# A change to a kernel

A Trainium2 kernel in raw Bass. Each change is traced through the code before it is run; then its result is given, and at the end why.

## The inputs

The reference program's inputs, by name, type and shape:

~~~text
L0_attn_hidden_states: float32 [2, 512, 512]
L0_attn_in_proj_w: float32 [18560, 512]
L0_attn_conv_w: float32 [10240, 1, 4]
L0_attn_conv_b: float32 [10240]
L0_attn_dt_bias: float32 [128]
L0_attn_D: float32 [128]
L0_attn_norm_w: float32 [8192]
L0_attn_out_proj_w: float32 [512, 8192]
L0_ffn_W_q: int32 [512, 512]
L0_ffn_scales: float32 [512, 8]
L0_ffn_zeros: float32 [512, 8]
L0_ffn_mask: int32 [512, 512]
L0_ffn_scale2: float32 [512, 1]
L0_ffn_bias: float32 [512]
L1_attn_Wq: float32 [4096, 512]
L1_attn_Wk: float32 [1024, 512]
L1_attn_Wv: float32 [1024, 512]
L1_attn_Wo: float32 [512, 4096]
L1_ffn_gate_wq: int32 [1376, 512]
L1_ffn_up_wq: int32 [1376, 512]
L1_ffn_down_wq: int32 [512, 1376]
L1_ffn_gate_scale: float32 [1376]
L1_ffn_up_scale: float32 [1376]
L1_ffn_down_scale: float32 [512]
~~~

## The kernel

This version passes the check below. Parts that the changes do not touch are left out, as marked.

~~~python
# ... lines 1 to 3 stand in the diff
from concourse import mybir
F32 = mybir.dt.float32
F16 = mybir.dt.float16
BF16 = mybir.dt.bfloat16
I32 = mybir.dt.int32
ALU = mybir.AluOpType
ACT = mybir.ActivationFunctionType
AX = mybir.AxisListType
P = 128
HS = 512
KT = HS // P
NB = 2
T = 512
TOK = NB * T
TT = TOK // P
CH = T // P
NG = 8
GC = 1024
HPG = 16
HD = 64
NHEAD = NG * HPG
XT = GC // P
# ... lines 26 to 31 stand in the diff
    return words.bitcast(F16)[..., 0::2]
class Core:
    def __init__(self, nc, ctx):
        self.nc, self.ctx = nc, ctx
    def sb(self, name, shape, dt=F32, ctx=None):
        return (ctx or self.ctx).enter_context(self.nc.sbuf_tensor(name, shape, dt))
    def sem(self, name):
        return self.ctx.enter_context(self.nc.semaphore(name))
def product(nc, out, lhs, rhs, first, last, skip=False):
    nc.tensor.matmul(out, lhs[0], rhs[0], start=first, stop=False, skip_group_check=skip)
    nc.tensor.matmul(out, lhs[0], rhs[1], start=False, stop=False, skip_group_check=skip)
    return nc.tensor.matmul(out, lhs[1], rhs[0], start=False, stop=last, skip_group_check=skip)
Tile = namedtuple("Tile", "n g b i u")
LAST_TILE = NG * NB * XT - 1
def tile_at(g, m):
    if isinstance(g, int) and not 0 <= 16 * g + m <= LAST_TILE:
        return None
    gg, mm = g + m // 16, m % 16
    return Tile(g * 16 + m, gg, mm // 8, mm % 8, gg * 2 + mm // 8)
# ... lines 51 to 64 left out
USE_SS, USE_B, USE_C, USE_CB, USE_BT = 0, 4, 7, 9, 11
USE_X_LAST = [1, 2, 3, 4, 5]
CONVS_BACK = [1, None, 2, 2, 2, 2, 1, 1]
def ring_bank(b, use):
    return (b + use) % 2
def x_use(s):
    return (USE_X_LAST if is_last_unit(s) else USE_X)[s.i]
def wait(eng, sem, value):
    if not (isinstance(value, int) and value <= 0):
        eng.wait_ge(sem, value)
class Scan:
    def __init__(self, k, io, aw, ctx):
        self.k, self.nc, self.io = k, k.nc, io
        def sb(name, shape, dt=F32):
            return k.sb(name, shape, dt, ctx)
# ... lines 80 to 83 left out
        self.wo_lo = [sb(f"wolo{i}", [P, HS], F16) for i in range(XT)]
        self.taps = sb("taps", [P, NG, NB, CT, 5])
# ... lines 86 to 89 left out
        self.cst, self.dtt, self.wdec, self.cd = (sb(n, [P, TT, NG, HPG]) for n in ("cst", "dtt", "wdec", "cd"))
        self.xc = [sb(f"xc{i}", [P, T]) for i in range(4)]
# ... lines 92 to 95 left out
        S = k.sem
# ... lines 97 to 132 left out
    def split(self, w, sem):
        self.nc.gpsimd.tensor_tensor(rest(w), w, lead(w), ALU.subtract).then_inc(sem, 1)
# ... lines 135 to 143 left out
    def split_wo(self, pool, g, i):
        pool.wait_ge(self.w_in[i], g * 48 + 48)
        w = self.wo[i % 2][:]
        self.nc.gpsimd.tensor_tensor(self.wo_lo[i][:], w, lead(w), ALU.subtract).then_inc(self.wo_ok, 1)
    def lead_wo(self, act, g, i):
        act.wait_ge(self.w_in[i], g * 48 + 48)
        self.nc.scalar.copy(self.wo_hi[i][:], lead(self.wo[i % 2][:])).then_inc(self.wo_lead, 1)
    def project(self, w, b, bank, sem):
        k, x = self.k, slice(b * T, (b + 1) * T)
        for kt in range(KT):
            mm = product(self.nc, k.bank[bank][:, :], (lead(w[:, kt]), rest(w[:, kt])), (k.xhi[:, kt, x], k.xlo[:, kt, x]),
                         kt == 0, kt == KT - 1)
        mm.then_inc(sem, 1)
    def tap(self, act, q, bank, dst, g, b, j):
        act.wait_ge(self.xp_ready, q + 1)
        self.nc.scalar.activation(dst[:], self.k.bank[bank][:, :], ACT.Identity, scale=self.taps[:, bass.ds(g, 1), b, j, 3:4].squeeze(1),
                                  bias=self.taps[:, bass.ds(g, 1), b, j, 4:5].squeeze(1)).then_inc(self.tap_done, 1)
# ... lines 161 to 163 left out
    def conv(self, dve, q, bank, dst, g, b, j, d):
# ... lines 165 to 168 left out
        self.nc.vector.scalar_tensor_tensor(
            out=dst[:, d:T], in0=self.k.bank[bank][:, 0:T - d], scalar=self.taps[:, bass.ds(g, 1), b, j, 3 - d:4 - d].squeeze(1),
            in1=dst[:, d:T], op0=ALU.mult, op1=ALU.add).then_inc(self.conv_step, 1)
def setup(k, io, sc):
    nc = k.nc
    with ExitStack() as tmp:
        hidT = k.sb("hidT", [P, KT, TOK], F32, tmp)
        wdt = k.sb("wdt", [P, KT, P], F32, tmp)
        col = k.sb("dt_cols", [P, 2], F32, tmp)
        raw = k.sb("dt_raw", [P, TOK], F32, tmp)
        t1 = k.sb("dt_t1", [P, TOK], F32, tmp)
        dt = k.sb("dt", [P, TOK], F32, tmp)
        cs = k.sb("cs", [P, TOK], F32, tmp)
        keep = k.sb("keep", [P, TOK], F32, tmp)
# ... lines 183 to 188 stand in the diff
        hi_ok, lo_ok, dtp = k.sem("su_hi"), k.sem("su_lo"), k.sem("su_dtproj")
        a, v, g = k.sem("su_act"), k.sem("su_dve"), k.sem("su_pool")
        rows = k.sem("su_rows")
        tr, ev = k.sem("su_tr"), k.sem("su_ev")
        consts = k.sem("su_consts")
        tables = [(t, j) for t in range(4) for j in range(TT // 4)]
        first = [(0, 0, sc.xcB), (1, 1, sc.xcC[0]), (2, 0, sc.xc[0]), (3, 1, sc.xc[1]), (4, 0, sc.xc[2])]
        with nc.Block() as block:
            @block.sync
            def _(sp):
# ... lines 199 to 202 left out
                for dst, name in ((sc.taps, "conv"), (k.ident, "ident"), (sc.tri, "tri"), (sc.D, "D"), (sc.nw, "norm")):
# ... lines 204 to 211 left out
                sp.dma_start(io["cs_rows"].rearrange("g h t -> (g h) t"), cs[:]).then_inc(rows, 16)
                sp.wait_ge(a, 3)
                sp.dma_start(io["ecs_rows"].rearrange("g h t -> (g h) t"), ecsT[:]).then_inc(rows, 16)
# ... lines 215 to 223 left out
            def _(pe):
# ... lines 225 to 236 left out
                    if q >= 2:
                        pe.wait_ge(sc.conv_step, 3 * (q - 2) + 3)
                    sc.project(sc.wx[tile], 0, bank, sc.xp_ready)
                def turn_tables(uses):
                    for n in uses:
                        t, j = tables[n]
# ... lines 243 to 249 stand in the diff
                            pe.wait_ge(g, TT)
                        if n >= 4:
                            pe.wait_ge(ev, n - 3)
                        for i in range(4):
                            out, c = k.bank[4 + n % 4][:, i * P:(i + 1) * P], 4 * j + i
                            if t == 3:
                                mm = nc.tensor.matmul(out, sc.ones[:], cdd[:, c], start=True, stop=True)
                            else:
                                mm = nc.tensor.transpose(out, (cs, dt, wdecT)[t][:, c * P:(c + 1) * P], k.ident[:])
# ... lines 259 to 267 left out
            def _(act):
                for kt in range(KT):
                    act.wait_ge(hid_in[kt], 16)
                    nc.scalar.copy(k.xhi[:, kt], hidT[:, kt]).then_inc(hi_ok, 1)
                act.wait_ge(v, 3)
                nc.scalar.activation(t1[:], t1[:], ACT.Exp).then_inc(a, 1)
                act.wait_ge(a, 1)
# ... lines 275 to 281 stand in the diff
                                                bias=cs[:, (c + 1) * P - 1:(c + 1) * P])
                last.then_inc(a, 1)
                nc.scalar.activation(cdT[:], cs[:, P - 1::P], ACT.Exp).then_inc(a, 1)
# ... lines 285 to 292 stand in the diff
                    if q < 4:
                        evacuate(2 * q)
                        evacuate(2 * q + 1)
                    if q:
                        sc.silu(act, q - 1, first[q - 1][2])
                sc.silu(act, 4, first[4][2])
            @block.vector
            def _(dve):
# ... lines 301 to 306 stand in the diff
                    dve.wait_ge(hi_ok, kt + 1)
                    nc.vector.tensor_tensor(k.xlo[:, kt], hidT[:, kt], k.xhi[:, kt], ALU.subtract).then_inc(lo_ok, 1)
                for b in range(NB):
                    dve.wait_ge(dtp, b + 1)
                    dve.wait_ge(dt_in, 16 * 2)
                    last = nc.vector.tensor_scalar(raw[:, b * T:(b + 1) * T], k.bank[4 + b][:, 0:T], col[:, 0:1], None, ALU.add)
# ... lines 313 to 319 left out
                nc.vector.scalar_tensor_tensor(out=dt[:], in0=raw[:], scalar=0.0, in1=t1[:],
                                               op0=ALU.max, op1=ALU.add).then_inc(v, 1)
                dve.wait_ge(v, 5)
                nc.vector.tensor_scalar(dt[:], dt[:], 0.001, None, ALU.max).then_inc(v, 1)
                dve.wait_ge(v, 6)
                nc.vector.tensor_scalar(dt[:], dt[:], 100.0, None, ALU.min).then_inc(v, 1)
# ... lines 326 to 332 stand in the diff
                for q, (tile, bank, dst) in enumerate(first):
                    for d in range(1, 4):
                        sc.conv(dve, q, bank, dst, 0, 0, tile, d)
            @block.gpsimd
            def _(pool):
# ... lines 338 to 349 left out
class Linear:
    def __init__(self, k, io, sc, free, ctx):
# ... lines 352 to 360 left out
        self.mean16 = k.sb("mean16", [P, P], F16, ctx)
        self.sc_ones = sc.ones
        S = k.sem
# ... lines 364 to 382 left out
    def make_bias(self, pool):
        pool.wait_ge(self.b_in, 16)
        self.nc.gpsimd.tensor_tensor(rest(self.b), self.b, lead(self.b), ALU.subtract).then_inc(self.b_ok, 1)
    def make_a(self, pool, kt):
# ... lines 387 to 390 left out
        self.nc.gpsimd.tensor_tensor(w, q, w, ALU.subtract).then_inc(self.made, 1)
        pool.wait_ge(self.made, 6 * kt + 2)
        self.nc.gpsimd.tensor_tensor(w, w, self.s[kt], ALU.mult).then_inc(self.made, 1)
    def make_b(self, pool, kt):
# ... lines 395 to 403 left out
        self.nc.gpsimd.tensor_tensor(rest(w), w, lead(w), ALU.subtract).then_inc(self.split, 1)
    def ones(self, act):
        self.nc.scalar.activation(self.mean16[:], self.sc_ones[:], ACT.Copy, scale=1.0 / P).then_inc(self.ones_ok, 1)
    def multiply(self, pe, t, bank, tokens):
        k, x, b = self.k, slice(t * P, (t + 1) * P), t // CH
        pe.wait_ge(self.norms[b].lo, tokens)
# ... lines 410 to 414 left out
        for kt in range(KT):
# ... lines 416 to 418 left out
            mm = product(self.nc, bank[:, :], (k.xhi[:, kt, x], k.xlo[:, kt, x]), (lead(w), rest(w)), False, kt == KT - 1)
# ... lines 420 to 424 left out
        dve.wait_ge(self.added[b], t % CH + 1)
def mixer(k, io, sc, aw):
    nc = k.nc
    with ExitStack() as tmp:
        def sb(name, shape, dt=F32):
# ... lines 430 to 436 stand in the diff
        yhi = [sb(f"yhi{i}", [P, T], F16) for i in range(2)]
        ylo = [sb(f"ylo{i}", [P, T], F16) for i in range(2)]
# ... lines 439 to 445 stand in the diff
        S = k.sem
# ... lines 447 to 452 stand in the diff
        cs_done, xw_done, acc_done, rstd_done = S("cs_done"), S("xw_done"), S("acc_done"), S("rstd_done")
        Y, W, OUT = k.bank[2], k.bank[3], k.bank[4:8]
        def slots(eng, first, slot):
            first()
            slot(0, 0)
# ... lines 458 to 464 left out
        def of_heads(table, t, c0, c1):
            return (table[:, CH * t.b + c0:CH * t.b + c1, bass.ds(t.g, 1), 2 * t.i:2 * t.i + 2].squeeze(2)
                    .unsqueeze(3).to_broadcast([P, c1 - c0, 2, HD]))
        def by_head(x):
            return x.rearrange("p c (h d) -> p c h d", d=HD)
        def chan(table, t):
            return table[:, bass.ds(t.g, 1), t.b, t.i:t.i + 1].squeeze(1)
        def bank_SS(units, b):
            return Y if isinstance(units, int) and units == NG * NB else k.bank[ring_bank(b, USE_SS)]
        def next_unit(s):
            return None if is_last_unit(s) else Tile(s.u * 8 + 8, s.g + s.b, 1 - s.b, 0, s.u + 1)
        with nc.Block() as block:
# ... lines 477 to 554 left out
                        sc.load_wo(sp, s.g, mm + 1)
                    if mm == 15 and more:
                        sc.load_wo(sp, s.g + 1, 0)
                slots(sp, first, slot)
            @block.tensor
            def _(pe):
                def scan(t):
                    pe.wait_ge(m_done, t.n + 1)
                    pe.wait_ge(cs_done, t.n + 1)
                    pe.wait_ge(gz_done, t.n + 1)
                    for c in range(CH):
                        cols = slice(c * P, (c + 1) * P)
                        for h in range(2):
                            r = slice(h * HD, (h + 1) * HD)
                            mm = nc.tensor.matmul(Y[r, cols], xt[t.i % 2][:, c, r], E[t.i % 4][:, h, c], start=True, stop=c == 0,
                                                  skip_group_check=True)
                        for h in range(2 if c else 0):
                            r = slice(h * HD, (h + 1) * HD)
                            mm = nc.tensor.matmul(Y[r, cols], st[t.i % 2][:, c - 1, r], sc.ecs[t.i % 4][:, h, (c - 1) * P:c * P],
# ... lines 574 to 583 stand in the diff
                    pe.wait_ge(sc.xc_done, conv_of_tile(g, m) + 1)
                    wait(pe, s_step, 3 * t.n)
                    for c in range(CH):
                        mm = nc.tensor.transpose(W[:, c * P:(c + 1) * P], sc.xc[t.i % 4][:, c * P:(c + 1) * P], k.ident[:])
                    mm.then_inc(xt_ready, 1)
                def gate(t):
                    pe.wait_ge(sc.wz_ok, t.g * XT + (t.i + 1))
                    wait(pe, y_done, t.n)
                    sc.project(sc.wz[t.i], t.b, 2, z_ready)
                def output(t, half):
# ... lines 594 to 600 left out
                    for c in (2 * half, 2 * half + 1):
                        x = slice(c * P, (c + 1) * P)
                        mm = product(nc, OUT[c][:, :], (yhi[t.i % 2][:, x], ylo[t.i % 2][:, x]), (sc.wo_hi[t.i][:], sc.wo_lo[t.i][:]),
                                     t.i == 0, t.i == XT - 1, skip=True)
                    mm.then_inc(out_half, 1)
                def products_CB(t):
                    pe.wait_ge(sc.xc_done, conv_of_C(t) + 1)
                    bank = k.bank[ring_bank(1 - t.b, USE_CB)]
# ... lines 609 to 612 left out
                def turn_B(t):
                    pe.wait_ge(cbm_done, t.u + 1)
                    bank = k.bank[ring_bank(1 - t.b, USE_BT)]
# ... lines 616 to 624 left out
                def first():
# ... lines 626 to 628 left out
                    gate(t)
                    turn_B(t)
                    states(t)
# ... lines 632 to 638 left out
                def tail(s):
# ... lines 640 to 642 left out
                    if s.i == 6:
                        pe.wait_ge(sc.conv_step, 3 * (conv_of_tile(NG - 1, 15)) + 3)
                        norms[0].turn(pe, 1, k.bank[0], 1)
                        pe.wait_ge(norms[0].lo, 1)
                        norms[0].turn(pe, 2, k.bank[1], 2)
                    if s.i == 7:
                        pe.wait_ge(norms[0].lo, 2)
                        norms[0].turn(pe, 3, k.bank[0], 3)
                        lin.multiply(pe, 0, k.bank[1], 3)
# ... lines 652 to 661 stand in the diff
                        free_bank(s)
                        pe.wait_ge(sc.wx_ok, t.g * CT + (t.i + 3))
# ... lines 664 to 673 stand in the diff
                        pe.wait_ge(sc.wx_ok, nu.g * CT + 1)
                        sc.project(sc.wx[0], nu.b, ring_bank(s.b, USE_B), sc.xp_ready)
                    if nu and s.i == 4:
                        pe.wait_ge(sc.conv_step, 3 * (conv_of_slot(s, "C") - 2) + 3)
                        pe.wait_ge(sc.wx_ok, nu.g * CT + 2)
                        sc.project(sc.wx[1], nu.b, ring_bank(s.b, USE_C), sc.xp_ready)
# ... lines 680 to 682 left out
                    if nu and s.i == 5:
                        products_CB(nu)
                    if nu and s.i == 6:
                        turn_B(nu)
                slots(pe, first, slot)
                n0, n1 = norms
# ... lines 689 to 692 left out
                pe.wait_ge(s_step, 3 * LAST_TILE + 3)
                lin.multiply(pe, 2, W, 4)
# ... lines 695 to 702 left out
                n1.turn(pe, 4, OUT[0], 0)
                n1.turn(pe, 5, OUT[1], 1)
                lin.multiply(pe, 4, OUT[0], 1)
                n1.turn(pe, 6, OUT[2], 2)
                n1.turn(pe, 7, OUT[3], 3)
                lin.multiply(pe, 5, OUT[1], 2)
                pe.wait_ge(lin.added[0], 3)
                n0.turn(pe, 2, W, 6)
# ... lines 711 to 714 left out
                for t in range(CH):
                    n1.turn(pe, CH + t, OUT[t], CH + t)
            @block.scalar
            def _(act):
                def decays(t):
                    act.wait_ge(sc.csr_in[t.i % 2], (t.g * 8 + (t.b * 4 + t.i // 2 + 1)) * 16)
                    for h in range(2):
                        for c in range(CH):
                            ins = nc.scalar.activation(E[t.i % 4][:, h, c], sc.csr[t.i % 2][:, h, c * P:(c + 1) * P], ACT.Relu,
                                                       scale=-1.0, bias=head(sc.cst, t, c, h))
                    ins.then_inc(clip_done, 1)
                def exps(t):
                    act.wait_ge(clip_done, t.n + 1)
                    nc.scalar.activation(E[t.i % 4][:], E[t.i % 4][:], ACT.Exp, scale=-1.0).then_inc(exp_done, 1)
                def square(t):
                    act.wait_ge(yg_done, t.n + 1)
                    if t.i:
                        act.wait_ge(acc_done, t.n)
                    nc.scalar.activation((sq if t.i else acc[t.b])[:], u[t.i % 2][:], ACT.Square).then_inc(sq_done, 1)
                def leading(t):
                    nc.scalar.activation(yhi[t.i % 2][:], u[t.i % 2][:], ACT.Copy, scale=chan(sc.nw, t)).then_inc(hi_done, 1)
# ... lines 736 to 753 stand in the diff
                                exps(tile_at(g, m + d))
                    square(s)
                    leading(s)
                    if m % 16 < XT:
                        sc.lead_wo(act, s.g, m % 16)
                    t, nu = tile_at(g, m + 3), next_unit(s)
                    if t:
                        q = conv_of_slot(s, "x")
                        wait(act, y_done, s.n)
                        sc.tap(act, q, ring_bank(s.b, x_use(s)), sc.xc[t.i % 4], t.g, t.b, 2 + t.i)
                        decays(t)
                    if tile_at(g, m + 1):
                        gate(tile_at(g, m + 1))
                    if t:
                        sc.silu(act, q, sc.xc[t.i % 4])
                    if nu and s.i == 2:
                        act.wait_ge(bt_ready, s.u + 1)
                        sc.tap(act, conv_of_slot(s, "B"), ring_bank(s.b, USE_B), sc.xcB, nu.g, nu.b, 0)
                        sc.silu(act, conv_of_slot(s, "B"), sc.xcB)
                    if nu and s.i == 4:
                        sc.tap(act, conv_of_slot(s, "C"), ring_bank(s.b, USE_C), sc.xcC[nu.b], nu.g, nu.b, 1)
                        sc.silu(act, conv_of_slot(s, "C"), sc.xcC[nu.b])
                    if nu and s.i == 6:
                        turned_B(nu, ring_bank(s.b, USE_BT))
                    if is_last_unit(s):
                        tail(s)
                n0, n1 = norms
# ... lines 781 to 802 left out
                n1.normalise(act, 4, 0)
                n1.normalise(act, 5, 1)
                n1.leading(act, 4, OUT[0], 0)
                n1.leading(act, 5, OUT[1], 1)
                n1.normalise(act, 6, 2)
                n1.normalise(act, 7, 3)
                n1.leading(act, 6, OUT[2], 2)
                n1.leading(act, 7, OUT[3], 3)
                n0.normalise(act, 2, 6)
                n0.leading(act, 2, W, 6)
                n0.normalise(act, 3, 7)
                n0.leading(act, 3, k.bank[1], 7)
                for t in range(CH + 1):
                    if t < CH:
                        n1.normalise(act, CH + t, CH + t)
                    if t:
                        n1.leading(act, CH + t - 1, OUT[t - 1], CH + t - 1)
            @block.vector
            def _(dve):
# ... lines 822 to 827 left out
                def state(t, c):
                    if c == 0:
                        dve.wait_ge(st_ready, t.n + 1)
                        nc.vector.tensor_copy(st[t.i % 2][:, 0], W[:, 0:P]).then_inc(s_step, 1)
                        return
                    dve.wait_ge(s_step, 3 * t.n + c)
                    for h in range(2):
                        r = slice(h * HD, (h + 1) * HD)
                        mm = nc.vector.scalar_tensor_tensor(
                            out=st[t.i % 2][:, c, r], in0=st[t.i % 2][:, c - 1, r], scalar=head(sc.cd, t, c, h),
                            in1=W[:, c * P + h * HD:c * P + (h + 1) * HD], op0=ALU.mult, op1=ALU.add)
                    mm.then_inc(s_step, 1)
                def turned_x(t):
# ... lines 841 to 846 stand in the diff
                                            sc.tri[:].unsqueeze(1).to_broadcast([P, CH, P]), ALU.mult).then_inc(cbm_done, 1)
                def mean_square(units, b):
                    dve.wait_ge(ss_ready, units)
                    nc.vector.tensor_scalar(ms[:], bank_SS(units, b)[:, 0:CH], SPREAD ** 2 / GC, EPS * SPREAD ** 2,
                                            ALU.mult, ALU.add).then_inc(ms_done, 1)
# ... lines 852 to 859 left out
                    dve.wait_ge(out_half, units * 16 - (1 - half))
                    for c in (2 * half, 2 * half + 1):
                        add_chunk(b, c)
                def first():
                    dve.sem_inc(ms_done, 1)
# ... lines 865 to 870 stand in the diff
                    turned_x(tile_at(0, 1))
                def slot(g, m):
                    s, n1, n2, n3 = (tile_at(g, m + d) for d in range(4))
                    nu = next_unit(s)
                    ended = s.i == 0 and not (isinstance(s.u, int) and s.u == 0)
# ... lines 876 to 893 stand in the diff
                        for d in range(1, 4):
                            sc.conv(dve, q, bank, dst, t.g, t.b, j, d)
                            if d < 3 and behind[d - 1]:
                                behind[d - 1]()
                    def remainder():
# ... lines 899 to 914 stand in the diff
                    if is_last_unit(s):
                        tail(s)
                n0, n1 = norms
                def tail(s):
                    if 1 <= s.i <= 4:
                        dve.wait_ge(evac_done, 4 * (NG * NB - 1) + s.i)
                        n0.moments(dve, s.i - 1, s.i - 1)
                    if s.i == 5:
                        n0.remainder(dve, 0, k.bank[1], 0)
                    if s.i == 6:
                        n0.remainder(dve, 1, k.bank[0], 1)
                        n0.remainder(dve, 2, k.bank[1], 2)
                    if s.i == 7:
                        n0.remainder(dve, 3, k.bank[0], 3)
                def last_chunk(c):
                    add_chunk(1, c)
                    dve.wait_ge(evac_done, 4 * NG * NB + (c + 1))
                    n1.moments(dve, CH + c, c)
# ... lines 933 to 943 left out
                n0.remainder(dve, 0, k.bank[0], 4)
                n1.remainder(dve, 4, OUT[0], 0)
                last_chunk(3)
                n1.remainder(dve, 5, OUT[1], 1)
                n0.remainder(dve, 1, Y, 5)
                add_linear(n0, 2, W)
                n1.remainder(dve, 6, OUT[2], 2)
                add_linear(n0, 3, k.bank[1])
                n1.remainder(dve, 7, OUT[3], 3)
                add_linear(n1, 4, OUT[0])
                n0.remainder(dve, 2, W, 6)
                add_linear(n1, 5, OUT[1])
                n0.remainder(dve, 3, k.bank[1], 7)
                add_linear(n1, 6, OUT[2])
                n1.remainder(dve, 4, OUT[0], 4)
                add_linear(n1, 7, OUT[3])
                for t in range(1, CH):
                    n1.remainder(dve, CH + t, OUT[t], CH + t)
            @block.gpsimd
            def _(pool):
                def decayed_C(t):
                    pool.wait_ge(sc.ecs_in[t.i % 2], (t.g * 8 + (t.b * 4 + t.i // 2 + 1)) * 16)
                    pool.wait_ge(sc.xc_done, conv_of_C(t) + 1)
                    e = sc.ecs[t.i % 4]
                    nc.gpsimd.tensor_tensor(e[:], e[:], sc.xcC[t.b][:, P:T].unsqueeze(1).to_broadcast([P, 2, T - P]),
# ... lines 969 to 976 stand in the diff
                        return
                    pool.wait_ge(sq_done, t.n + 1)
                    wait(pool, acc_done, t.n)
                    nc.gpsimd.tensor_tensor(acc[t.b][:], acc[t.b][:], sq[:], ALU.add).then_inc(acc_done, 1)
                def root(units):
                    pool.wait_ge(ms_done, units + 1)
                    nc.gpsimd.tensor_tensor(rstd[:], ms[:], k.mhalf[:].to_broadcast([P, CH]), ALU.pow).then_inc(rstd_done, 1)
# ... lines 984 to 994 stand in the diff
                    accumulate(s)
                    if s.i == 0 and not (isinstance(s.u, int) and s.u == 0):
                        root(s.u)
                    if more:
                        if mm == 4:
# ... lines 1000 to 1012 left out
                n0, n1 = norms
# ... lines 1014 to 1041 left out
                for c in range(CH):
                    n1.scale_and_shift(pool, CH + c, c)
                n0.scale_and_shift(pool, 2, 6)
                n0.scale_and_shift(pool, 3, 7)
                for c in range(CH):
                    n1.scale_and_shift(pool, CH + c, CH + c)
class LayerNorm:
    def __init__(self, k, name):
# ... lines 1050 to 1054 left out
        S = k.sem
        self.stats_done, self.aggr_done, self.var_eps = S(name + "stats_done"), S(name + "aggr_done"), S(name + "var_eps")
        self.rstd_done, self.shift_done, self.normed = S(name + "rstd"), S(name + "shift"), S(name + "normed")
        self.turned, self.hi, self.lo = S(name + "turned"), S(name + "hi"), S(name + "lo")
# ... lines 1059 to 1066 left out
    def remainder(self, dve, t, bank, e):
        dve.wait_ge(self.turned, e + 1)
        dve.wait_ge(self.hi, e + 1)
        s = slice(t * P, (t + 1) * P)
        self.nc.vector.tensor_tensor(self.k.xlo[:, :, s], bank[:, :].rearrange("p (i t) -> p i t", t=P),
                                     self.k.xhi[:, :, s], ALU.subtract).then_inc(self.lo, 1)
# ... lines 1073 to 1082 left out
    def normalise(self, act, t, e):
        act.wait_ge(self.shift_done, e + 1)
        self.nc.scalar.activation(self.k.resid[:, t], self.k.resid[:, t], ACT.Identity, scale=self.rstd[:, e % TT:e % TT + 1],
                                  bias=self.shift[:, e % TT:e % TT + 1]).then_inc(self.normed, 1)
    def leading(self, act, t, bank, e):
        act.wait_ge(self.turned, e + 1)
        self.nc.scalar.copy(self.k.xhi[:, :, t * P:(t + 1) * P],
                            bank[:, :].rearrange("p (i t) -> p i t", t=P)).then_inc(self.hi, 1)
# ... lines 1091 to 1096 left out
def layernorm(k, ln):
    nc, N = k.nc, THIRD_NORM
    with nc.Block() as block:
        @block.vector
        def _(dve):
            for t in range(TT + 3):
                if t < TT:
                    ln.statistics(t, N + t)
                if t >= 3:
                    ln.remainder(dve, t - 3, k.bank[t - 3], N + t - 3)
# ... lines 1107 to 1130 left out
P_SCALE = 1024.0
class AttentionWeights:
    def __init__(self, k, io, ctx):
        self.k, self.nc, self.io = k, k.nc, io
        def sb(name, shape, dt=F32):
            return k.sb(name, shape, dt, ctx)
# ... lines 1137 to 1139 left out
        S = k.sem
# ... lines 1141 to 1143 left out
        def sb(name, shape):
            return self.k.sb(name, shape, F32, ctx)
# ... lines 1146 to 1160 left out
    def cast_tables(self, act):
        act.wait_ge(self.tabs_in, 48)
        self.nc.scalar.copy(self.mask16[:], self.mask[:]).then_inc(self.cast, 1)
        self.nc.scalar.copy(self.ident16[:], self.k.ident[:]).then_inc(self.cast, 1)
    def split(self, s, i):
        w = self.wkv[s][:] if i == 0 else (self.wq if i < 3 else self.wo)[s][:, 0:2] if i % 2 else (self.wq if i < 3 else self.wo)[s][:, 2:4]
        self.nc.gpsimd.tensor_tensor(rest(w), w, lead(w), ALU.subtract).then_inc(self.w_ok, 1)
# ... lines 1168 to 1178 left out
def attention(k, io, aw):
    nc = k.nc
    with ExitStack() as tmp:
        def sb(name, shape, dt=F32):
            return k.sb(name, shape, dt, tmp)
# ... lines 1184 to 1192 left out
        qhi, qlo = ([sb(f"q{n}{i}", [P, T], F16) for i in range(4)] for n in ("hi", "lo"))
        khi, klo = ([sb(f"k{n}{i}", [P, T], F16) for i in range(NB)] for n in ("hi", "lo"))
        vhi, vlo = ([sb(f"v{n}{i}", [P, CH, P], F16) for i in range(NB)] for n in ("hi", "lo"))
        pthi, ptlo = sb("pthi", [P, 1280], F16), sb("ptlo", [P, 1280], F16)
        ohi, olo = ([sb(f"o{n}{i}", [P, QH, T], F16) for i in range(NB)] for n in ("hi", "lo"))
# ... lines 1198 to 1201 left out
        S = k.sem
# ... lines 1203 to 1242 left out
        with nc.Block() as block:
# ... lines 1244 to 1258 left out
            def _(pe):
                def project(kind, bank, s, b, h):
                    x = slice(b * T, (b + 1) * T)
                    if kind in "qk":
                        for kt in range(KT):
                            w = wq[s][:, kt, h * P:(h + 1) * P] if kind == "q" else wkv[s][:, kt, 0:P]
                            mm = product(nc, k.bank[bank][:, :], (lead(w), rest(w)), (k.xhi[:, kt, x], k.xlo[:, kt, x]),
                                         kt == 0, kt == KT - 1)
                    else:
                        for t in range(CH):
                            x = slice(b * T + t * P, b * T + (t + 1) * P)
                            for kt in range(KT):
                                w = wkv[s][:, kt, P:2 * P]
                                mm = product(nc, k.bank[bank][:, t * P:(t + 1) * P], (k.xhi[:, kt, x], k.xlo[:, kt, x]),
                                             (lead(w), rest(w)), kt == 0, kt == KT - 1)
                    mm.then_inc(proj_ready, 1)
                def scores(n, g, b, h, first=False):
# ... lines 1276 to 1279 left out
                    for i in (3, 2, 0, 1):
# ... lines 1281 to 1283 left out
                        product(nc, out, (qhi[h % 4][:, q], qlo[h % 4][:, q]), (khi[b][:, ks], klo[b][:, ks]), True, False)
# ... lines 1285 to 1297 left out
                def attend(n, g, b):
                    pe.wait_ge(pv_free, n + 1)
                    for j in range(CH):
# ... lines 1301 to 1304 left out
                        mm = product(nc, k.bank[7][:, j * P:T], (vhi[b][:, j], vlo[b][:, j]), (pthi[:, ps], ptlo[:, ps]),
                                     j == 0, j == CH - 1)
                    mm.then_inc(pv_ready, 1)
                def output(b, bank, s, t):
                    for h in range(QH):
                        x = slice(t * P, (t + 1) * P)
                        w = wo[s][:, h]
                        mm = product(nc, k.bank[bank][:, :], (ohi[b][:, h, x], olo[b][:, h, x]), (lead(w), rest(w)),
# ... lines 1313 to 1357 left out
            def _(act):
                def exps(n, h):
                    act.wait_ge(nmax_done, n + 1)
                    for i in (3, 2, 0, 1):
                        bank, at = S_AT[i]
                        ins = nc.scalar.activation(pr[h % 2][:, P_OFF[i]:P_OFF[i] + (i + 1) * P], k.bank[bank][:, at:at + (i + 1) * P],
                                                   ACT.Exp, bias=nmx[h % 2][:, i:i + 1], scale=SCALE,
                                                   accum_out=sums[h % 2][:, i:i + 1])
                    ins.then_inc(exp_done, 1)
                def normalise(n, h):
                    act.wait_ge(exp_done, n + 1)
                    act.wait_ge(rsum_done, n + 1)
                    for i in range(CH):
                        s = slice(P_OFF[i], P_OFF[i] + (i + 1) * P)
                        ins = nc.scalar.activation(pr[h % 2][:, s], pr[h % 2][:, s], ACT.Copy, scale=rsum[h % 2][:, i:i + 1])
                    ins.then_inc(norm_done, 1)
                def leading_q(n, h):
                    act.wait_ge(q_ok, n + 1)
                    nc.scalar.copy(qhi[h % 4][:], qT[h % 2][:]).then_inc(q_hi, 1)
                def leading_k(u, b):
                    act.wait_ge(k_ok, u + 1)
                    nc.scalar.copy(khi[b][:], kT[:]).then_inc(kv_hi, 1)
                def leading_v(u, b):
                    act.wait_ge(v_ok, u + 1)
                    nc.scalar.copy(vhi[b][:], v[:]).then_inc(kv_hi, 1)
# ... lines 1383 to 1390 left out
                def body(g, s, p):
                    for b in range(NB):
                        for h in range(QH):
                            n = item(g, b, h)
                            for u, (bank, at, size) in enumerate(EVAC):
# ... lines 1396 to 1398 left out
                                nc.scalar.copy(pthi[:, at:at + size], k.bank[bank][:, 0:size]).then_inc(pt_hi, 1)
# ... lines 1400 to 1405 left out
                            nc.scalar.activation(ohi[b][:, h], k.bank[7][:, :], ACT.Copy,
                                                 scale=1.0 / P_SCALE).then_inc(ohi_done, 1)
# ... lines 1408 to 1411 left out
            def _(dve):
# ... lines 1413 to 1419 left out
                def serve(kind, ahead, bank, n, u, b, h):
# ... lines 1421 to 1425 left out
                    elif kind == "k":
# ... lines 1427 to 1444 left out
                def rest_of_p(n, u):
                    bank, at, size = EVAC[u]
                    dve.wait_ge(pt_hi, 3 * n + u + 1)
                    nc.vector.tensor_tensor(ptlo[:, at:at + size], k.bank[bank][:, 0:size], pthi[:, at:at + size],
                                            ALU.subtract).then_inc(pt_lo, 1)
# ... lines 1450 to 1466 left out
                def body(g, s, p):
                    for b in range(NB):
                        for h in range(QH):
# ... lines 1470 to 1475 left out
                            for i, (kind, what) in enumerate(uses):
# ... lines 1477 to 1480 left out
                                elif kind != "o":
# ... lines 1482 to 1486 left out
                            nc.vector.scalar_tensor_tensor(out=olo[b][:, h], in0=k.bank[7][:, :], scalar=1.0 / P_SCALE,
                                                           in1=ohi[b][:, h], op0=ALU.mult,
                                                           op1=ALU.subtract).then_inc(pv_free, 1)
# ... lines 1490 to 1497 left out
            def _(pool):
# ... lines 1499 to 1504 left out
                def rest_of_q(n, h):
                    pool.wait_ge(q_hi, n + 1)
                    nc.gpsimd.tensor_tensor(qlo[h % 4][:], qT[h % 2][:], qhi[h % 4][:], ALU.subtract).then_inc(q_lo, 1)
                def rest_of_k(u, b):
                    pool.wait_ge(kv_hi, 2 * u + 1)
                    nc.gpsimd.tensor_tensor(klo[b][:], kT[:], khi[b][:], ALU.subtract).then_inc(kv_lo, 1)
                def rest_of_v(u, b):
                    pool.wait_ge(kv_hi, 2 * u + 2)
                    nc.gpsimd.tensor_tensor(vlo[b][:], v[:], vhi[b][:], ALU.subtract).then_inc(kv_lo, 1)
# ... lines 1514 to 1573 left out
def swiglu(k, out):
    nc = k.nc
    with ExitStack() as tmp:
        def sb(name, shape, dt=F32):
            return k.sb(name, shape, dt, tmp)
        hg, sc = sb("half_gs", [P, IT]), sb("gu_scale", [P, IT])
        th = [sb(f"th{i}", [P, T]) for i in range(2)]
        h = [sb(f"h{i}", [P, T]) for i in range(2)]
        hhi = [sb(f"hhi{i}", [P, T], F16) for i in range(2)]
        hlo = [sb(f"hlo{i}", [P, T], F16) for i in range(2)]
        add = [sb(f"down{i}", [P, HS]) for i in range(2)]
        ln = k.norms[0]
        S = k.sem
# ... lines 1587 to 1601 left out
        with nc.Block() as block:
# ... lines 1603 to 1658 left out
            def _(act):
                act.wait_ge(scales, 4)
                def body(n, b, i, parity, rows, first, last):
                    q = par(b, parity)
                    act.wait_ge(g_ready, n + 1)
                    nc.scalar.activation(th[q][0:rows], k.bank[q][0:rows, :], ACT.Tanh,
                                         scale=hg[0:rows, bass.ds(i, 1)]).then_inc(tanh_done, 1)
                    act.wait_ge(h_done, n + 1)
                    nc.scalar.copy(hhi[q][0:rows], h[q][0:rows]).then_inc(hi_done, 1)
# ... lines 1668 to 1709 left out
            def _(pool):
                def body(n, b, i, parity, rows, first, last):
                    q = par(b, parity)
                    pool.wait_ge(hi_done, n + 1)
                    nc.gpsimd.tensor_tensor(hlo[q][0:rows], h[q][0:rows], hhi[q][0:rows], ALU.subtract).then_inc(lo_done, 1)
# ... lines 1715 to 1720 left out
def program(nc, io, out):
    with ExitStack() as ctx:
        k = Core(nc, ctx)
        k.bank = [ctx.enter_context(nc.psum_tensor(f"bank{i}", [P, 512], F32)) for i in range(8)]
        k.resid = k.sb("resid", [P, TT, HS])
        k.xhi = k.sb("xhi", [P, KT, TOK], F16)
        k.xlo = k.sb("xlo", [P, KT, TOK], F16)
# ... lines 1728 to 1746 left out
def layouts(i):
    import numpy as np
# ... lines 1749 to 1760 left out
    taps = np.concatenate([cB.reshape(NG, 1, P, 5), cC.reshape(NG, 1, P, 5), cx.reshape(NG, XT, P, 5)], 1)
# ... lines 1762 to 1773 left out
    return {
# ... lines 1775 to 1783 left out
        "conv": per_sequence(taps.transpose(2, 0, 1, 3)),
# ... lines 1785 to 1807 left out
def kernel(**inputs):
    import numpy as np
    import concourse.bacc as bacc
    from concourse.bass_utils import run_bass_kernel_spmd
# ... lines 1812 to 1822 left out
~~~

## The check

Each version is built for the chip and then run in the instruction-level simulator with its race detector on. The run must end, and the outputs must be finite and agree with the reference within bounds. A version can fail by a data race, a semaphore race, a deadlock, NaN or inf, wrong values, a read of memory that it has not written, or a refusal by the build. The simulator fills memory that was never written with NaN and refuses most reads of bytes that still belong to an earlier tile.

## Change 1, to the kernel above

~~~diff
--- before.py
+++ after.py
@@ -1,3 +1,4 @@
+import math
 from collections import namedtuple
 from contextlib import ExitStack
 import concourse.bass as bass
@@ -26,6 +27,7 @@
 CT = XT + 2
 EPS = 1e-5
 SPREAD = 4.0
+X_SCALE = 16.0
 def lead(words):
     return words.bitcast(BF16)[..., 1::2]
 def rest(words):
@@ -183,6 +185,7 @@
         ecsT = k.sb("ecsT", [P, TOK], F32, tmp)
         wdecT = t1
         cdT = k.sb("cdT", [P, TT], F32, tmp)
+        less = k.sb("less", [P, 1], F32, tmp)
         cdd = k.sb("cdd", [P, TT, P], F32, tmp)
         loaded, dt_in = k.sem("su_loaded"), k.sem("su_dt_in")
         hid_in = [k.sem(f"su_hid_in{i}") for i in range(KT)]
@@ -243,7 +246,7 @@
                         if n == 0:
                             pe.wait_ge(loaded, 16 * 5)
                             pe.wait_ge(v, 9)
-                            pe.wait_ge(consts, 4)
+                            pe.wait_ge(consts, 5)
                         if n == 4:
                             pe.wait_ge(a, 4)
                         if n == 6:
@@ -275,7 +278,8 @@
                 act.wait_ge(v, 4)
                 nc.scalar.activation(t1[:], t1[:], ACT.Ln).then_inc(a, 1)
                 act.wait_ge(v, 9)
-                nc.scalar.activation(ecsT[:], cs[:], ACT.Exp).then_inc(a, 1)
+                act.wait_ge(consts, 5)
+                nc.scalar.activation(ecsT[:], cs[:], ACT.Exp, bias=less[:]).then_inc(a, 1)
                 for c in range(TT):
                     s = slice(c * P, (c + 1) * P)
                     last = nc.scalar.activation(wdecT[:, s], cs[:, s], ACT.Exp, scale=-1.0,
@@ -285,8 +289,9 @@
                 def evacuate(n):
                     t, j = tables[n]
                     act.wait_ge(tr, n + 1)
-                    nc.scalar.copy((sc.cst, sc.dtt, sc.wdec, sc.cd)[t][:, 4 * j:4 * j + 4].rearrange("p c g h -> p c (g h)"),
-                                   k.bank[4 + n % 4][:, :].rearrange("p (c h) -> p c h", h=P)).then_inc(ev, 1)
+                    nc.scalar.activation((sc.cst, sc.dtt, sc.wdec, sc.cd)[t][:, 4 * j:4 * j + 4].rearrange("p c g h -> p c (g h)"),
+                                         k.bank[4 + n % 4][:, :].rearrange("p (c h) -> p c h", h=P), ACT.Copy,
+                                         scale=X_SCALE if t == 2 else 1.0).then_inc(ev, 1)
                 act.wait_ge(loaded, 16 * 5)
                 for q, (tile, bank, dst) in enumerate(first):
                     sc.tap(act, q, bank, dst, 0, 0, tile)
@@ -301,6 +306,7 @@
                 nc.vector.memset(k.mhalf[:], -0.5).then_inc(consts, 1)
                 nc.vector.memset(sc.ones[:], 1.0).then_inc(consts, 1)
                 nc.vector.memset(keep[:], 1.0).then_inc(consts, 1)
+                nc.vector.memset(less[:], -math.log(X_SCALE)).then_inc(consts, 1)
                 dve.wait_ge(consts, 3)
                 nc.vector.memset(keep[:, 0::P], 0.0).then_inc(consts, 1)
                 for kt in range(KT):
@@ -326,7 +332,7 @@
                 dve.wait_ge(v, 7)
                 nc.vector.tensor_scalar(raw[:], dt[:], col[:, 1:2], None, ALU.mult).then_inc(v, 1)
                 dve.wait_ge(v, 8)
-                dve.wait_ge(consts, 4)
+                dve.wait_ge(consts, 5)
                 nc.vector.tensor_tensor_scan(cs[:], keep[:], raw[:], 0.0, ALU.mult, ALU.add).then_inc(v, 1)
                 dve.wait_ge(loaded, 16 * 5)
                 nc.vector.tensor_scalar(sc.nw[:], sc.nw[:], SPREAD, None, ALU.mult).then_inc(v, 1)
@@ -430,7 +436,8 @@
             return k.sb(name, shape, dt, tmp)
         E = [sb(f"E{i}", [P, 2, CH, P]) for i in range(4)]
         xt = [sb(f"xt{i}", [P, CH, P]) for i in range(2)]
-        xw = [sb(f"xw{i}", [P, CH - 1, P]) for i in range(2)]
+        xw = sb("xw", [P, CH - 1, P])
+        xwhi, xwlo = ([sb(f"xw{n}{i}", [P, CH - 1, P], F16) for i in range(2)] for n in ("hi", "lo"))
         st = [sb(f"st{i}", [P, CH - 1, P]) for i in range(2)]
         u = [sb(f"u{i}", [P, T]) for i in range(2)]
         gz = [sb(f"gz{i}", [P, T]) for i in range(2)]
@@ -439,7 +446,7 @@
         sq = sb("sq", [P, T])
         acc = [sb(f"acc{i}", [P, T]) for i in range(NB)]
         cbm = [sb(f"cbm{i}", [P, CH, P]) for i in range(NB)]
-        bt = [sb(f"bt{i}", [P, CH - 1, P]) for i in range(NB)]
+        bthi, btlo = ([sb(f"bt{n}{i}", [P, CH - 1, P], F16) for i in range(NB)] for n in ("hi", "lo"))
         ms, rstd = sb("ms", [P, CH]), sb("rstd", [P, CH])
         lin = Linear(k, io, sc, (cbm[0][:].rearrange("p c t -> p (c t)"), acc[0][:]), tmp)
         norms = lin.norms
@@ -447,6 +454,7 @@
         y_ready, st_ready, xt_ready, z_ready = S("y_ready"), S("st_ready"), S("xt_ready"), S("z_ready")
         out_half, cb_ready, bt_ready, ss_ready = S("out_half"), S("cb_ready"), S("bt_ready"), S("ss_ready")
         clip_done, exp_done, sq_done, hi_done, gz_done, bt_done = S("clip_done"), S("exp_done"), S("sq_done"), S("hi_done"), S("gz_done"), S("bt_done")
+        xwhi_done, btlo_done, xwlo_done = S("xwhi_done"), S("btlo_done"), S("xwlo_done")
         y_done, yg_done, s_step, m_done, xt_done = S("y_done"), S("yg_done"), S("s_step"), S("m_done"), S("xt_done")
         lo_done, cbm_done = S("lo_done"), S("cbm_done")
         ms_done, evac_done = S("ms_done"), S("evac_done")
@@ -574,10 +582,12 @@
                                                   start=False, stop=True, skip_group_check=True)
                     mm.then_inc(y_ready, 1)
                 def states(t):
-                    pe.wait_ge(xw_done, t.n + 1)
-                    pe.wait_ge(bt_done, t.u + 1)
+                    pe.wait_ge(xwlo_done, t.n + 1)
+                    pe.wait_ge(btlo_done, t.u + 1)
+                    pe.wait_ge(xt_done, t.n + 1)
                     for c in range(CH - 1):
-                        mm = nc.tensor.matmul(W[:, c * P:(c + 1) * P], bt[t.b][:, c], xw[t.i % 2][:, c], start=True, stop=True)
+                        mm = product(nc, W[:, c * P:(c + 1) * P], (bthi[t.b][:, c], btlo[t.b][:, c]),
+                                     (xwhi[t.i % 2][:, c], xwlo[t.i % 2][:, c]), True, True)
                     mm.then_inc(st_ready, 1)
                 def turn_x(g, m):
                     t = tile_at(g, m)
@@ -652,10 +662,8 @@
                 def slot(g, m):
                     s = tile_at(g, m)
                     scan(s)
-                    if tile_at(g, m + 1):
-                        states(tile_at(g, m + 1))
                     if s.i == 0 and not (isinstance(s.u, int) and s.u == 0):
-                        pe.wait_ge(bt_done, s.u + 1)
+                        pe.wait_ge(btlo_done, s.u + 1)
                         sum_squares(1 - s.b, s.u, s.n)
                     t = tile_at(g, m + 3)
                     if t:
@@ -664,10 +672,11 @@
                         sc.project(sc.wx[2 + t.i], t.b, ring_bank(s.b, x_use(s)), sc.xp_ready)
                     if is_last_unit(s):
                         tail(s)
+                    if tile_at(g, m + 1):
+                        states(tile_at(g, m + 1))
+                        gate(tile_at(g, m + 1))
                     if tile_at(g, m + 2):
                         turn_x(g, m + 2)
-                    if tile_at(g, m + 1):
-                        gate(tile_at(g, m + 1))
                     nu = next_unit(s)
                     if nu and s.i == 2:
                         pe.wait_ge(sc.conv_step, 3 * (conv_of_slot(s, "B") - 2) + 3)
@@ -736,18 +745,25 @@
                 def gate(t):
                     act.wait_ge(z_ready, t.n + 1)
                     nc.scalar.activation(gz[t.i % 2][:], Y[:, :], ACT.Silu).then_inc(gz_done, 1)
+                def leading_x(t):
+                    act.wait_ge(xw_done, t.n + 1)
+                    wait(act, st_ready, t.n - 1)
+                    nc.scalar.copy(xwhi[t.i % 2][:], xw[:]).then_inc(xwhi_done, 1)
                 def turned_B(t, bank):
                     act.wait_ge(bt_ready, t.u + 1)
-                    nc.scalar.copy(bt[t.b][:], k.bank[bank][:, 0:(CH - 1) * P].rearrange("p (c n) -> p c n", n=P)).then_inc(bt_done, 1)
+                    nc.scalar.copy(bthi[t.b][:], k.bank[bank][:, 0:(CH - 1) * P].rearrange("p (c n) -> p c n", n=P)).then_inc(bt_done, 1)
                 def first():
                     decays(tile_at(0, 0))
                     decays(tile_at(0, 1))
                     exps(tile_at(0, 0))
                     gate(tile_at(0, 0))
                     turned_B(tile_at(0, 0), ring_bank(1, USE_BT))
+                    leading_x(tile_at(0, 0))
                     decays(tile_at(0, 2))
                 def slot(g, m):
                     s = tile_at(g, m)
+                    if tile_at(g, m + 1):
+                        leading_x(tile_at(g, m + 1))
                     if m % 2 == 0:
                         for d in (1, 2):
                             if tile_at(g, m + d):
@@ -841,6 +857,10 @@
                     dve.wait_ge(xt_ready, t.n + 1)
                     nc.vector.tensor_tensor(by_head(xt[t.i % 2][:]), by_head(W[:, :].rearrange("p (c d) -> p c d", d=P)),
                                             of_heads(sc.dtt, t, 0, CH), ALU.mult).then_inc(xt_done, 1)
+                def rest_of_B(t, bank):
+                    dve.wait_ge(bt_done, t.u + 1)
+                    nc.vector.tensor_tensor(btlo[t.b][:], k.bank[bank][:, 0:(CH - 1) * P].rearrange("p (c n) -> p c n", n=P),
+                                            bthi[t.b][:], ALU.subtract).then_inc(btlo_done, 1)
                 def masked_CB(t, bank):
                     dve.wait_ge(cb_ready, t.u + 1)
                     nc.vector.tensor_tensor(cbm[t.b][:], k.bank[bank][:, :].rearrange("p (c t) -> p c t", t=P),
@@ -865,6 +885,7 @@
                     dve.sem_inc(evac_done, 4)
                     turned_x(tile_at(0, 0))
                     masked_CB(tile_at(0, 0), ring_bank(1, USE_CB))
+                    rest_of_B(tile_at(0, 0), ring_bank(1, USE_BT))
                     for c in range(CH - 1):
                         state(tile_at(0, 0), c)
                     masked(tile_at(0, 0))
@@ -876,18 +897,14 @@
                     dve.wait_ge(y_ready, s.n + 1)
                     nc.vector.scalar_tensor_tensor(out=u[s.i % 2][:], in0=sc.xc[s.i % 4][:], scalar=chan(sc.D, s), in1=Y[:, :],
                                                    op0=ALU.mult, op1=ALU.add).then_inc(y_done, 1)
-                    if n1:
-                        state(n1, 0)
                     dve.wait_ge(y_done, s.n + 1)
                     nc.vector.tensor_tensor(u[s.i % 2][:], u[s.i % 2][:], gz[s.i % 2][:], ALU.mult).then_inc(yg_done, 1)
                     if n1:
-                        state(n1, 1)
-                        state(n1, 2)
                         masked(n1)
                     if ended:
                         mean_square(s.u, s.b)
-                    if n2:
-                        turned_x(n2)
+                    if n1:
+                        state(n1, 0)
                     def taps(kind, dst, t, j, behind=(None, None)):
                         q = conv_of_slot(s, kind)
                         bank = ring_bank(s.b, x_use(s) if kind == "x" else USE_B if kind == "B" else USE_C)
@@ -899,16 +916,23 @@
                         dve.wait_ge(hi_done, s.n + 1)
                         nc.vector.scalar_tensor_tensor(out=ylo[s.i % 2][:], in0=u[s.i % 2][:], scalar=chan(sc.nw, s),
                                                        in1=yhi[s.i % 2][:], op0=ALU.mult, op1=ALU.subtract).then_inc(lo_done, 1)
+                    remainder()
+                    if n1:
+                        state(n1, 1)
                     if n3:
-                        taps("x", sc.xc[n3.i % 4], n3, 2 + n3.i, (remainder, None))
-                    else:
-                        remainder()
+                        taps("x", sc.xc[n3.i % 4], n3, 2 + n3.i, (lambda: state(n1, 2), None))
+                    elif n1:
+                        state(n1, 2)
+                    if n2:
+                        turned_x(n2)
                     if nu and s.i == 2:
                         taps("B", sc.xcB, nu, 0)
                     if nu and s.i == 4:
                         taps("C", sc.xcC[nu.b], nu, 1)
                     if nu and s.i == 5:
                         masked_CB(nu, ring_bank(s.b, USE_CB))
+                    if nu and s.i == 6:
+                        rest_of_B(nu, ring_bank(s.b, USE_BT))
                     if ended:
                         for half in range(2):
                             add_output(s.u, 1 - s.b, half)
@@ -969,8 +993,12 @@
                                             ALU.mult).then_inc(cs_done, 1)
                 def decayed_x(t):
                     pool.wait_ge(xt_done, t.n + 1)
-                    nc.gpsimd.tensor_tensor(by_head(xw[t.i % 2][:]), by_head(xt[t.i % 2][:, 0:CH - 1]), of_heads(sc.wdec, t, 0, CH - 1),
+                    wait(pool, xwlo_done, t.n)
+                    nc.gpsimd.tensor_tensor(by_head(xw[:]), by_head(xt[t.i % 2][:, 0:CH - 1]), of_heads(sc.wdec, t, 0, CH - 1),
                                             ALU.mult).then_inc(xw_done, 1)
+                def rest_of_x(t):
+                    pool.wait_ge(xwhi_done, t.n + 1)
+                    nc.gpsimd.tensor_tensor(xwlo[t.i % 2][:], xw[:], xwhi[t.i % 2][:], ALU.subtract).then_inc(xwlo_done, 1)
                 def accumulate(t):
                     if t.i == 0:
                         pool.sem_inc(acc_done, 1)
@@ -984,11 +1012,13 @@
                 def first():
                     decayed_C(tile_at(0, 0))
                     decayed_x(tile_at(0, 0))
+                    rest_of_x(tile_at(0, 0))
                     decayed_x(tile_at(0, 1))
                 def slot(g, m):
                     s, mm = tile_at(g, m), m % 16
                     more = not (isinstance(s.g, int) and s.g == NG - 1)
                     if tile_at(g, m + 1):
+                        rest_of_x(tile_at(g, m + 1))
                         decayed_C(tile_at(g, m + 1))
                     if mm < XT:
                         sc.split_wo(pool, s.g, mm)
~~~

### Trace

1. Hunks in order.
- `import math`; `X_SCALE = 16.0`.
- setup: `less` [P,1]; `consts` goes from 4 to 5 increments; `ecsT` gets a bias; `evacuate` becomes an ACT.Copy scaled for t == 2.
- mixer buffers: `xw` becomes one buffer plus `xwhi`, `xwlo` (F16, two each); `bt` becomes `bthi`, `btlo`. New semaphores `xwhi_done`, `btlo_done`, `xwlo_done`.
- PE: `states` becomes a three-product sum with new waits; in `slot`, `states` moves from after `scan` to after `tail`, and `gate` moves before `turn_x`.
- ACT: `leading_x`; `turned_B` writes `bthi`.
- DVE: `rest_of_B`; `masked(n1)` moves ahead of all three `state(n1, ...)`; `turned_x(n2)` moves after the x taps.
- Pool: `decayed_x` waits on `xwlo_done`; `rest_of_x` is added.

2. `consts`. DVE order is mhalf 1, ones 2, keep 3, less 4, then `wait_ge(consts, 3)`, then the strided `keep` memset 5. All increments come from one engine. The Trainium skill's PSUM page states that the VectorE queue is strict FIFO, so 3 means `keep` is written. The scan waits for 5, and ACT waits for 5 before reading `less`. Those bytes are written before they are read.

3. Scale. `ecsT = exp(cs - ln 16)`, one sixteenth. Table index 2 is `wdec`, times 16. The state obeys `st[c] = st[c-1]*cd + W`, with `cd` unchanged, so `st` is 16 times larger; the carried term multiplies it by `ecs`, which holds C/16. The product is unchanged. The direct term uses E and `xt`, neither of which is scaled. The values agree.

4. `states` operands. `bthi[t.b][:, c]` and `xwhi[..][:, c]` are [128,128] F16, legal for the PE, with fp32 output into W columns c*128 to c*128+127. With `first` and `last` True, the flags are start, continue, stop. Does the start for c = 1 damage c = 0? It clears bits of the bank, but group 0 is already complete and gets no later accumulation. The three groups run one after another, so the sums stand.

5. `xw` as one buffer. For tile n+2, `decayed_x` waits for `xwlo_done` >= n+2, so `rest_of_x(n+1)` has read `xw`. That waited for `xwhi_done` n+2, so ACT's read is finished too. `xwhi[(n+1)%2]` was last read by `states(n-1)`; `leading_x(n+1)` waits for `st_ready` >= n, which is exactly that. `xwlo` inherits the order through `xwhi_done`. First trips: tiles 0 and 1 have waits of -1 and 0, skipped properly because both halves are fresh.

6. BT bank. In unit u at i = 6, ACT reads bank (b+11)%2, then DVE reads it after `bt_done`. Who overwrites it next? Use 0 of the next unit lies in bank (1-b)%2, which is the same bank; PE now waits for `btlo_done, s.u + 1` before `sum_squares`. For unit 0, `states` in `first` waits for `btlo_done` 1 before any later write. No conflict is left on that bank.

7. Cycle check for slot n. `leading_x(n+1)` needs `xw_done` n+2, hence `turned_x(n+1)` in DVE slot n-1, hence `turn_x(n+1)` in PE slot n-1, which needs `state(n, 2)`, placed ahead of `turned_x` on DVE. `state(n,2)` sits behind the first x convolution, whose tap needs `project` in PE slot n-1, issued before `states(n)`. No cycle shows in the printed lines. The placement of the later `decayed_x` calls is in omitted Pool lines.

8. `masked` moved. What guards `st` for `scan`? It waits:
`pe.wait_ge(m_done, t.n + 1)`, `pe.wait_ge(cs_done, t.n + 1)`, `pe.wait_ge(gz_done, t.n + 1)`,
and reads `st[t.i % 2][:, c - 1, r]` for c = 1, 2, 3. There is no `s_step` wait. Before the change DVE ran `state(n1,0..2)` and then `masked(n1)`, so `m_done` covered all three writes by the engine's order. Now `masked(n1)` comes first, and `m_done` says nothing about `st`.

9. Does another PE wait replace it? Middle trip, scan(50): PE slot 49 ended its visible scan-related work with `turn_x` for tile 51, which has `wait(pe, s_step, 3 * t.n)`, i.e. 153 = 3*51. That covers tiles 0 to 50, each with three steps, so `st` of tile 50 is complete. For tile 0, DVE's `first` still runs its states before `masked`. These trips close.

10. Last trip. LAST_TILE = 8*2*8 - 1 = 127. PE slot 126 calls `turn_x` only `if tile_at(g, m + 2)`; tile 128 gives None, so no wait for `s_step` 384 occurs. PE slot 126 runs `states(127)` and `gate(127)`; then `scan(127)` opens slot 127. Its waits:
- `m_done` 128: from `masked(127)`, DVE slot 126, ahead of every state of 127.
- `cs_done` 128: Pool's `decayed_C(127)`, independent of `st`.
- `gz_done` 128: ACT's `gate(127)` after `z_ready`, independent of the last states.

DVE meanwhile still has `state(127,0)`, `remainder()`, `state(127,1)`, then `elif n1: state(n1, 2)` to do. It cannot even begin `state(127,0)` until `st_ready` 128.

11. Could the omitted lines after the C projection (680 to 682) close this? They are not shown. If `output(126)` stands there and waits for `lo_done` 127, that would order only `state(127,0)`, since `remainder()` precedes `state(127,1)` and `state(127,2)`. The tail at i = 6 is before `states`, and its `lo` waits concern norms. The printed `pe.wait_ge(s_step, 3 * LAST_TILE + 3)` stands after all slots, too late. So PE reads `st[1][:, 1]` and `[:, 2]` with nothing printed that orders them after DVE's writes.

12. Remaining accesses. W reuse in the steady state: `states` waits for `xt_done`, so `turned_x` has read the transposes; `turn_x` waits for `s_step`. `st[(n+1)%2]` was last read by scan(n-1), and DVE waits for `y_ready` n+1 before rewriting it. These hold. Growth in SBUF is about 1.5 KiB against an unseen total.

13. Weighing. Constants, scale, split buffers and bank handover hold. The fault is at tile 127: `masked` passed the states, and the wait that otherwise stands in disappears for the last tile. The old contents of `st[1]` are finite data from tile 125, so the unordered read would appear as a race rather than NaN; wrong values are only the secondary consequence. The forecast is a data race between PE's `scan(127)` and DVE's `state(127, 1)` and `state(127, 2)`.

Verdict before the run: it fails with a data race (chance of passing: 10 in 100).

### Result

The version failed with a data race.

~~~text
RaceCondition: Single-core race (core 0)
READ(st1) without proper synchronization with prior op WRITE(st1) which is DVE instruction #1887, but this READ is only synchronized with DVE instructions through #1886.
Prior Instruction I-8732 : DVE TensorCopy wait:S[st_ready]>=128 out=[dt.float32@st1_set:[[384, 128], [1, 128]]] in=[dt.float32@bank3_set:[[512, 128], [1, 128]]]  update:S[s_step]++1
Current Instruction I-4169 :  PE Matmult out=[dt.float32@bank2_set+128:[[512, 64], [1, 128]]] in=[dt.float32@ecs3_set:[[768, 128], [1, 128]], dt.float32@st1_set:[[384, 128], [1, 64]]] start_tensor_calc=False stop_tensor_calc=True tile_size=(128, 64) tile_position=(0, 0) 
~~~

## Trying a fix

Steps 8 and 10 found it. The READ is carried term c = 1 in `scan(127)`; the WRITE, DVE #1887 waiting for `st_ready` >= 128, is `state(127, 0)`. The read is ordered only through #1886. `scan` must itself wait for the three `s_step` counts of its tile.

~~~diff
--- before.py
+++ after.py
@@ -569,4 +569,5 @@
                 def scan(t):
                     pe.wait_ge(m_done, t.n + 1)
+                    pe.wait_ge(s_step, 3 * t.n + 3)
                     pe.wait_ge(cs_done, t.n + 1)
                     pe.wait_ge(gz_done, t.n + 1)
~~~

For tile 127 the wait is 384, reached only after `state(127, 2)`, so all three slices of `st1` are ordered. DVE reaches it without anything from `scan(127)`: `states(127)` is already issued, and `remainder()` needs only tile 126. Earlier tiles already meet this count through `turn_x`, so no new cycle is expected. The risk is a fault in omitted lines or in the later tail that the first stop hid. Chance of passing: 86 in 100.

The patched version passed the check.

The pass bears out that the order after its own state steps was all that `scan` lacked under the check; no hunk was tested alone, and the patched version was not run on a chip. For tile 0 the call of `turn_x` in `first` stands on left-out lines, and the printed cover is `m_done`, since DVE's `first` runs the states before `masked`. The patch cures the fault and keeps the change. It gives up one overlap: at tile 127 the direct products, which read no `st`, now wait too. The wait need not stand at the head of `scan`. By the printed code, one just before the carried products, or one for 384 in slot 126 after `states(127)`, would also order the reads; neither was run.

## Why change 1 failed

The rule comes from the Trainium skill's architecture page: engines run in parallel and synchronise only through semaphores, so a count vouches only for what its engine had finished, or had learned through its own waits, before raising it. Before the change, DVE issued all three `state(n1, ...)` ahead of `masked(n1)`, and `m_done` therefore covered `st`. A chip could read tile 125's state and give wrong values (not run).

The trace in hindsight. Steps 8 to 10 decided it and hold. Recounted: 3\*51 = 153, 3\*128 = 384, 8\*2\*8 - 1 = 127, and 1.5 KiB of growth all agree.

Step 13 names only `state(127, 1)` and `state(127, 2)`; the run stopped on `state(127, 0)`, which step 10 had listed as still pending. Step 11's conditional guess about `output(126)` on left-out lines is settled: nothing before the read orders even that first state. Step 6's "No conflict is left on that bank" rests on left-out `USE_X` and `free_bank` lines, and step 7 on left-out `decayed_x` calls. The patched version's pass shows no further fault under the check.

To carry over. When a producer is moved past the instruction whose semaphore vouched for it, list each consumer's remaining waits and test them on the first, a middle and the last trip. Here the last trip failed, because the wait inside the look-ahead `turn_x` for tile n+2 is not issued there.
